# A change to a kernel

A Trainium2 kernel in Tile. Each change is traced through the code before it is run; then its result is given, and at the end why.

## The inputs

From the reference program:

~~~python
kernel_name = 'mk_flamingo_gated_d2_seqx_r4_8e3410'
~~~

The reference program's inputs, by name, type and shape:

~~~text
x: float32 [16, 100, 256]
ctx_1024: float32 [16, 361, 256]
g_xattn: float32 [2]
g_ffn: float32 [2]
L0_xattn_wq: float32 [256, 256]
L0_xattn_bq: float32 [256]
L0_xattn_wk: float32 [256, 256]
L0_xattn_bk: float32 [256]
L0_xattn_wv: float32 [256, 256]
L0_xattn_bv: float32 [256]
L0_xattn_wo: float32 [256, 256]
L0_xattn_bo: float32 [256]
L0_xattn_w1: float32 [256, 1024]
L0_xattn_b1: float32 [1024]
L0_xattn_w2: float32 [1024, 256]
L0_xattn_b2: float32 [256]
L0_xattn_g1: float32 [256]
L0_xattn_be1: float32 [256]
L0_xattn_g2: float32 [256]
L0_xattn_be2: float32 [256]
L0_ffn_gate_w: float32 [256, 8]
L0_ffn_gate_b: float32 [8]
L0_ffn_w1: float32 [8, 256, 512]
L0_ffn_b1: float32 [8, 512]
L0_ffn_w2: float32 [8, 256, 512]
L0_ffn_b2: float32 [8, 512]
L0_ffn_wg: float32 [8, 512, 512]
L0_ffn_bg: float32 [8, 512]
L0_ffn_w3: float32 [8, 512, 256]
L0_ffn_b3: float32 [8, 256]
L1_xattn_Wq_w: float32 [256, 256]
L1_xattn_Wq_b: float32 [256]
L1_xattn_Wk_w: float32 [256, 256]
L1_xattn_Wk_b: float32 [256]
L1_xattn_Wv_w: float32 [256, 256]
L1_xattn_Wv_b: float32 [256]
L1_xattn_Wo_w: float32 [256, 256]
L1_xattn_Wo_b: float32 [256]
L1_ffn_norm_scale: float32 [256]
L1_ffn_wg: float32 [256, 16]
L1_ffn_bg: float32 [16]
L1_ffn_w1: float32 [16, 256, 512]
L1_ffn_b1: float32 [16, 512]
L1_ffn_w2: float32 [16, 256, 256]
L1_ffn_b2: float32 [16, 256]
~~~

## The kernel

This version passes the check below. Parts that the changes do not touch are left out, as marked.

~~~python
from contextlib import ExitStack
import concourse.bass as bass
import concourse.tile as tile
from concourse import mybir
from concourse._compat import with_exitstack
F32 = mybir.dt.float32
I32 = mybir.dt.int32
SP = mybir.EngineType.SP
PE, DVE = mybir.EngineType.PE, mybir.EngineType.DVE
AF = mybir.ActivationFunctionType
ALU = mybir.AluOpType
AX = mybir.AxisListType
PSUM = bass.MemoryType.PSUM
P = 128
B, T, S, D = 16, 100, 361, 256
H, HD = 16, 16
GB = 2
GT = GB * T
PRE = [range(b, b + GB) for b in range(0, B, GB)]
POST = PRE[:-1] + [range(b, b + 1) for b in PRE[-1]]
QT = 4 * T
DFF0, DFF = 1024, 512
E0, K0 = 8, 2
E1, K1, I1 = 16, 4, 256
EPS = 1e-5
LIMIT, ALPHA = 7.0, 1.702
FAR = 3.0e38
NTOK = B * T
BLK = 256
REGION = -(-NTOK // BLK) * BLK
def more_of(ne, k):
    return (NTOK * k - ne) // BLK
def likely_of(ne, k):
    return -(-(2 * NTOK * k - ne * BLK) // (2 * BLK))
NM0, NM1 = more_of(E0, K0), more_of(E1, K1)
NL0, NL1 = likely_of(E0, K0), likely_of(E1, K1)
KCH = [(0, 128), (128, 128), (256, S - 256)]
ROWS = ["bv0", "bo0", "b2", "g1", "be1", "g2", "be2", "bv1", "bo1", "ns"]
COLS = {}
# ... lines 40 to 44 left out
NCOLS = _at
NSMALL = 4 + E0 + E1
# ... lines 47 to 77 left out
):
    nc = tc.nc
    cp = ctx.enter_context(tc.tile_pool(name="const", bufs=1))
    wp = ctx.enter_context(tc.tile_pool(name="weights", bufs=2))
    xtp = ctx.enter_context(tc.tile_pool(name="xt", bufs=3))
    actp = ctx.enter_context(tc.tile_pool(name="act", bufs=6))
    tok = ctx.enter_context(tc.tile_pool(name="tok", bufs=8))
    sm = ctx.enter_context(tc.tile_pool(name="small", bufs=3))
    ps1 = ctx.enter_context(tc.tile_pool(name="ps1", bufs=4, space=PSUM))
    def big_ps(name):
        return ps2.tile([P, 2, 512], F32, tag="big", name=name)
    def one_ps(name):
        return ps1.tile([P, 512], F32, tag="one", name=name)
    def one_big(name):
        return ps2.tile([P, 2, BLK], F32, tag="big", name=name)
    def act(name):
        return actp.tile([P, 4, QT], F32, tag="act", name=name)
    def half(name):
        return actp.tile([P, 4, GT], F32, tag="half", bufs=4, name=name)
# ... lines 97 to 100 left out
    def attention_turn(n):
        nonlocal kvp, ps2
        turn.close()
        ps2 = turn.enter_context(
            tc.tile_pool(name=f"ps2a{n}", bufs=2 - n, space=PSUM, reuse_waits="tile")
        )
        kvp = turn.enter_context(tc.tile_pool(name=f"kv{n}", bufs=2, reuse_waits="tile"))
        vpads.clear()
        maxes.clear()
        for m in range(2 + n):
            v = kvp.tile([P, 3, H, 32], F32, tag=f"v{m}", bufs=1, name=f"v{n}_{m}")
            if n == 0:
                t = kvp.tile([T, 4, 32], F32, tag=f"mx{m}", bufs=1, name=f"mx{m}")
# ... lines 114 to 118 left out
    def experts_turn(n):
        nonlocal blk, ps2, midp
        turn.close()
        if n == 0:
            midp = mid.enter_context(tc.tile_pool(name="mid", bufs=1))
        else:
            mid.close()
        ps2 = turn.enter_context(tc.tile_pool(name=f"ps2e{n}", bufs=2, space=PSUM, reuse_waits="tile"))
        blk = turn.enter_context(tc.tile_pool(name=f"block{n}", bufs=3, reuse_waits="tile"))
    xall = cp.tile([T, B, D], F32, tag="x", name="x")
    xs = [xall[:, b, :] for b in range(B)]
    nc.sync.dma_start(xall[:, 0:GB, :], x[0:GB].rearrange("b t d -> t b d"))
    col = cp.tile([P, NCOLS], F32, tag="col", name="col")
    nc.gpsimd.dma_start(col, cols)
    con = cp.tile([P, 2 * P + E0 * E0 + E1 * E1], F32, tag="con", name="con")
# ... lines 134 to 136 left out
    before = {
        E0: con[:, 2 * P : 2 * P + E0 * E0],
        E1: con[:, 2 * P + E0 * E0 : 2 * P + E0 * E0 + E1 * E1],
    }
    small = cp.tile([P, NSMALL], F32, tag="smallrow", name="smallrow")
    nc.gpsimd.dma_start(small, smalls.partition_broadcast(P))
    rowt = {}
    def spread_rows(first, last, queue):
        t = cp.tile([P, last - first, D], F32, tag=f"row{first}", name=f"row{first}")
        queue.dma_start(t, rows[first:last].partition_broadcast(P))
        for k in range(first, last):
            rowt[ROWS[k]] = t[:, k - first, :]
    spread_rows(0, 2, nc.gpsimd)
    spread_rows(6, 7, nc.gpsimd)
    eps = cp.tile([P, 1], F32, tag="eps", name="eps")
    nc.vector.memset(eps, EPS)
    mhalf = cp.tile([P, 1], F32, tag="mhalf", name="mhalf")
    nc.vector.memset(mhalf, -0.5)
    eps2 = cp.tile([P, 1], F32, tag="eps2", name="eps2")
    nc.vector.memset(eps2, EPS * EPS)
    def rw(name, n=T):
        return rowt[name][:n]
    def cl(name, k):
        s, n = COLS[name]
        assert k < n
        return col[:, s + k : s + k + 1]
    def loaded(pool, tag, w, shape, **how):
        t = pool.tile([P, *shape], F32, tag=tag, name=f"{tag}_0", **how)
        nc.sync.dma_start(t, w.rearrange("(c p) f -> p c f", p=P))
        return t
    def context(b, name):
        cx = (midp or kvp).tile([P, 2, S], F32, tag="ctx", bufs=2, name=f"ctx_{name}")
        dma = nc.sync.dma_start(cx, ctxT[b].rearrange("(c p) s -> p c s", p=P))
        return cx, dma
    def biases_16(t, name, queue):
        for c in range(2):
            for u in range(2):
                k = COLS[name][0] + 2 * c + u
                at_rows = cols[:, k : k + 1].rearrange("(i r) o -> i r o", r=32)[:, 0:HD]
                queue.dma_start(t[64 * u : 64 * u + 64, c : c + 1], at_rows)
    def packed(w, to):
        return to.rearrange("p c (h d) -> p c h d", d=HD), w.rearrange("p c (h r) -> p c h r", r=32)[:, :, :, 0:HD]
# ... lines 179 to 182 left out
    bias_16 = cp.tile([P, 2, 2], F32, tag="bias0", name="bias0_16")
# ... lines 184 to 188 left out
    wk_16 = wp.tile([P, 2, D], F32, tag="w3", name="wk0_16")
    nc.vector.tensor_copy(*packed(wk, wk_16))
    k_16 = [wp.tile([P, 2, S], F32, tag=t, name=f"k_16_{t}") for t in ("w1", "w2")]
    rest = wp.tile([P, 1024], F32, tag="w2", name="wq0_16")
# ... lines 193 to 195 left out
    q_16 = wp.tile([P, 2, 512], F32, tag="w1", name="q_16")
    q_16 = [q_16[:, m, 0 : 2 * GT].rearrange("p (c q) -> p c q", c=2) for m in range(2)]
    kts = [kvp.tile([P, 4, S], F32, tag=f"kt{m}", bufs=1, name=f"kt0_{m}") for m in range(2)]
    qzs = [half(f"q_0_{m}") for m in range(2)]
    hs = [half(f"h_0_{m}") for m in range(2)]
    wo = wp.tile([P, 2, D], F32, tag="wo", name="wo0", bufs=1)
    w1 = wp.tile([P, 2, DFF0], F32, tag="wg", name="fw1")
    w2 = wp.tile([P, DFF0 // P, D], F32, tag="wg", name="fw2")
    def load_others():
        nc.sync.dma_start(xall[:, GB : 2 * GB, :], x[GB : 2 * GB].rearrange("b t d -> t b d"))
        spread_rows(2, 6, nc.sync)
        wo_rows = wo0.rearrange("(c h r) f -> h r c f", c=2, h=8)
        for h in range(8):
            nc.sync.dma_start(wo[HD * h : HD * (h + 1)], wo_rows[h, 0:HD])
    def load_later():
        nc.sync.dma_start(w1, fw1.rearrange("(c p) f -> p c f", p=P))
        nc.sync.dma_start(w2, fw2.rearrange("(c p) f -> p c f", p=P))
        nc.sync.dma_start(xall[:, 2 * GB :, :], x[2 * GB :].rearrange("b t d -> t b d"))
        spread_rows(7, 9, nc.sync)
    g0 = cp.tile([P, 2, E0], F32, tag="gate0", name="gate0")
    nc.gpsimd.dma_start(g0, gate0.rearrange("(c p) e -> p c e", p=P))
    g1 = cp.tile([P, 2, E1], F32, tag="gate1", name="gate1")
    nc.gpsimd.dma_start(g1, gate1.rearrange("(c p) e -> p c e", p=P))
    nscol = cp.tile([P, 2], F32, tag="nscol", name="nscol")
# ... lines 220 to 222 left out
    b3 = cp.tile([E0, D], F32, tag="b3", name="b3")
    nc.gpsimd.dma_start(b3, mb3)
    b2e = cp.tile([E1, D], F32, tag="b2e", name="b2e")
    nc.gpsimd.dma_start(b2e, eb2)
    tg = cp.tile([P, 4], F32, tag="tg", name="tg")
    nc.scalar.activation(tg, small[:, 0:4], AF.Tanh)
    def gated_row(name):
        nc.vector.tensor_scalar(rw(name), rw(name), tg[:T, 0:1], None, ALU.mult)
    def counted(name, shape, pattern, base=0, channel=0):
        n = cp.tile(shape, I32, tag="counted", name=f"{name}_i")
        nc.gpsimd.iota(n, pattern=pattern, base=base, channel_multiplier=channel)
        f = cp.tile(shape, F32, tag=name, name=name)
        nc.gpsimd.tensor_copy(f, n)
        return f
    tokid = counted("tokid", [P, B], [[T, B]], channel=1)
    padid = counted("padid", [P, BLK // P], [[P, BLK // P]], base=NTOK, channel=1)
    steps = counted("steps", [P, REGION // BLK], [[BLK, REGION // BLK]])
    ordinal = counted("ordinal", [P, max(NM1, E1)], [[1, max(NM1, E1)]])
    earlier = counted("earlier", [T, T], [[1, T]], channel=-1)
    nc.gpsimd.tensor_scalar(earlier, earlier, 0.0, None, ALU.is_gt)
    ones = cp.tile([T, P], F32, tag="ones", name="ones")
    nc.gpsimd.memset(ones, 1.0)
    padrow = cp.tile([P, BLK // P, D + 1 + E1], F32, tag="padrow", name="padrow")
    nc.gpsimd.memset(padrow, 0.0)
    nc.gpsimd.tensor_copy(padrow[:, :, D], padid)
    class Experts:
        def __init__(self, layer, ne, k, nm, naccs, scale=None):
            self.layer, self.ne, self.k, self.nm, self.scale = layer, ne, k, nm, scale
            self.width = D + 1 + ne
            self.rows = tc.dram_tile([ne * REGION + BLK, self.width], F32, name=f"rows{layer}")
            self.accs = [tc.dram_tile([NTOK + BLK, D], F32, name=f"acc{layer}_{n}") for n in range(naccs)]
            self.firsts = counted(f"firsts{layer}", [P, ne], [[REGION, ne]], base=1)
            self.masks = cp.tile([T, B, ne], F32, tag=f"masks{layer}", name=f"masks{layer}")
            self.scatters, self.seen = [], None
        def cleared(self, e):
            h = BLK // P
            pad = padrow[:, :, : self.width]
            n = REGION // BLK if e < self.ne else 1
            at = self.rows[e * REGION : e * REGION + n * BLK, :]
            at = at.rearrange("(r h p) c -> p h r c", p=P, h=h)
            return [
                nc.sync.dma_start(at[:, m], pad[:, m, None, :].to_broadcast([P, n, self.width])) for m in range(h)
            ]
        def zeroed(self):
            return [
                nc.sync.dma_start(
                    acc[0:NTOK, :].rearrange("(r p) d -> p r d", p=64),
                    padrow[:64, 0, None, :D].to_broadcast([64, NTOK // 64, D]),
                )
                for acc in self.accs[1:]
            ]
        def based(self, b):
            nc.sync.dma_start(self.accs[0][b * T : (b + 1) * T, :], xs[b])
        def sums(self, n, bs):
            return self.accs[n][bs.start * T : bs.stop * T, :].rearrange("(b t) d -> t b d", t=T)
        def noted(self, bs, rest, name):
            if self.seen is None:
                self.seen = sm.tile([T, GB, self.ne], F32, tag=f"seen{self.layer}", name=f"seen{self.layer}")
                nc.vector.memset(self.seen[:, 0, :], 0.0)
            t = self.seen
            self.seen = sm.tile([T, GB, self.ne], F32, tag=f"seen{self.layer}", name=f"seen_{name}")
            n = len(bs)
            for j in range(n):
                to = t[:, j + 1, :] if j + 1 < n else self.seen[:, 0, :]
                nc.vector.scalar_tensor_tensor(to, rest[:, j, :], -FAR, t[:, j, :], ALU.is_equal, ALU.add)
            return t
        def placed(self, bs, seen, name):
            ne, k, n = self.ne, self.k, len(bs)
            pp = one_ps(f"place_{name}")
            flat = "p j e -> p (j e)"
# ... lines 293 to 305 left out
            toi = sm.tile([T, GB, k], I32, tag="toi", name=f"toi_{name}")
# ... lines 307 to 322 left out
        def planned(self):
            ne, nm, layer = self.ne, self.nm, self.layer
            pc = one_ps(f"count{layer}")
            sums = sm.tile([T, ne], F32, tag="sums", bufs=1, name=f"sums{layer}")
            nc.vector.tensor_reduce(sums, self.masks.rearrange("p b e -> p e b"), AX.X, ALU.add)
            nc.tensor.matmul(pc[:, :ne], ones, sums, start=True, stop=True)
            cnt = blk.tile([P, ne], F32, tag="cnt", bufs=1, name=f"cnt{layer}")
            nc.vector.tensor_copy(cnt, pc[:, :ne])
            def work(name, *dims):
                n = 1
                for d in dims:
                    n *= d
                t = act(name).rearrange("p a q -> p (a q)")[:, :n]
                if len(dims) == 1:
                    return t
                return t.rearrange("p (a b) -> p a b", a=dims[0])
            ns = REGION // BLK - 1
            w = work(f"w0_{layer}", ne, ns)
            nc.vector.tensor_tensor(
                w,
                cnt[:, :, None].to_broadcast([P, ne, ns]),
                steps[:, None, 1:].to_broadcast([P, ne, ns]),
                ALU.is_gt,
            )
            nblk = blk.tile([P, ne], F32, tag="nblk", bufs=1, name=f"nblk{layer}")
# ... lines 348 to 355 left out
            lo = blk.tile([P, ne], F32, tag="lo", bufs=1, name=f"lo{layer}")
            nc.vector.tensor_reduce(lo, w, AX.X, ALU.add)
            hi = blk.tile([P, ne], F32, tag="hi", bufs=1, name=f"hi{layer}")
            nc.vector.tensor_tensor(hi, lo, nblk, ALU.add)
            self.of = of = blk.tile([P, nm, ne], F32, tag=f"of{layer}", bufs=1, name=f"of{layer}")
# ... lines 361 to 366 left out
            tab = blk.tile([P, 2 * nm + 1], F32, tag=f"tab{layer}", bufs=1, name=f"tab{layer}")
# ... lines 368 to 374 left out
            some = blk.tile([P, nm], F32, tag="some", bufs=1, name=f"some{layer}")
# ... lines 376 to 380 left out
            self.tab = cp.tile([1, 2 * nm + 1], I32, tag=f"tabi{layer}", name=f"tabi{layer}")
            nc.vector.tensor_copy(self.tab, tab[0:1])
        def value(self, at, most, engines):
            return nc.values_load(
                self.tab[0:1, at : at + 1], engines=engines, min_val=0, max_val=most,
                skip_runtime_bounds_check_because="computed from counts: an expert, a row, a count of blocks",
            )
        def fetched(self, i):
# ... lines 389 to 394 left out
            xg = blk.tile([P, 2, self.width], F32, tag="xg", bufs=4, name=f"xg{self.layer}_{i}")
# ... lines 396 to 398 left out
            for sent in self.scatters:
                tc.add_manual_dep(
# ... lines 401 to 405 left out
        def opened(self, i, xg):
# ... lines 407 to 409 left out
            else:
                w = blk.tile([P, 2, ne], F32, tag="wsel", name=f"wsel_{name}")
                of = self.of[:, i - ne, None, :].to_broadcast([P, 2, ne])
                nc.vector.tensor_tensor(w, xg[:, :, D + 1 :], of, ALU.mult)
                gt = blk.tile([P, 2], F32, tag="gt", name=f"bgt_{name}")
                nc.vector.tensor_reduce(gt, w, AX.X, ALU.add)
            ids = blk.tile([P, 2], I32, tag="ids", bufs=6, name=f"ids_{name}")
# ... lines 417 to 422 left out
            xt = blk.tile([P, 2, BLK], F32, tag="bxt", name=f"bxt_{name}")
# ... lines 424 to 431 left out
        def biases(self, i, names, nf):
            ne, ns = self.ne, len(names)
            at = COLS[names[0]][0]
            every = col[:, at : at + ns * ne * nf].rearrange("p (s e f) -> p s e f", s=ns, e=ne)
            if i < ne:
                return lambda s, f: every[:, s, i, f : f + 1]
            w = blk.tile([P, ns, nf, ne], F32, tag="bsel", name=f"bsel{self.layer}_{i}")
            of = self.of[:, i - ne, None, None, :].to_broadcast([P, ns, nf, ne])
            nc.vector.tensor_tensor(w, every.rearrange("p s e f -> p s f e"), of, ALU.mult)
            t = blk.tile([P, ns, nf], F32, tag="bias", name=f"bias{self.layer}_{i}")
            nc.vector.tensor_reduce(t, w, AX.X, ALU.add)
            return lambda s, f: t[:, s, f : f + 1]
        def closed(self, i, py, gt, ids):
            name = f"{self.layer}_{i}"
            y = blk.tile([P, 2, D], F32, tag="by", bufs=6, name=f"by_{name}")
# ... lines 447 to 450 left out
            for h in range(2):
                added = nc.gpsimd.indirect_dma_start(
                    out=self.accs[i % len(self.accs)][:, :],
                    out_offset=bass.IndirectOffsetOnAxis(ap=ids[:, h : h + 1], axis=0),
                    in_=y[:, h, :],
# ... lines 456 to 461 left out
    def normed(tiles, outs, name):
        n = len(tiles)
        st = sm.tile([T, n, 6], F32, tag="st", name=f"st_{name}")
        mv = sm.tile([T, n, 2], F32, tag="mv", name=f"mv_{name}")
# ... lines 466 to 468 left out
        rs = sm.tile([T, n], F32, tag="rs", name=f"rs_{name}")
# ... lines 470 to 474 left out
    def transposed(t, xt, j, name):
        pt = one_ps(f"tr_{name}")
        ptv = pt[:, 0 : 2 * T].rearrange("p (c q) -> p c q", c=2)
        for c in range(2):
            nc.tensor.transpose(ptv[:, c, :], t[:, c * P : (c + 1) * P], ident[:T, :T])
        nc.scalar.copy(xt[:, :, j * T : (j + 1) * T], ptv)
    def padded(to, t):
        for j in range(8):
            i, u = j % 4, j // 4
            last = nc.sync.dma_start(to[32 * i : 32 * i + HD, u::2], t[HD * j : HD * j + HD])
        return last
    def all_of(steps):
        while True:
            try:
                next(steps)
            except StopIteration as end:
                return end.value
    STOP = object()
    def weave_all(main, fills, loose, ratio):
# ... lines 494 to 506 left out
        rest = []
        for steps in parked + queue:
            if any(steps is f for f in fills):
                for _ in steps:
                    pass
            else:
                rest.append(steps)
        return rest
    def weave(main, fills, loose, ratio, due=0.0):
        queue, parked = [*loose, *fills], []
        for t in chain((0.0,), main):
            queue, parked = parked + queue, []
            due += 1.8 if t is None else ratio * t
            while due > 0 and queue:
                t = next(queue[0], STOP)
                if t is STOP:
                    queue.pop(0)
                elif t is None:
                    parked.append(queue.pop(0))
                else:
                    due -= t
        queue = parked + queue
        while any(steps is f for f in fills for steps in queue):
            queue = [steps for steps in queue if next(steps, STOP) is not STOP]
        return queue
    def keys0(b):
        kc, cx = k_16[b % 2], at[b]["cx"]
        at[b]["kt"] = kts[b % 2]
        for c in range(2):
            ps = one_ps(f"kps_0_{b}_{c}")
            for hc in range(2):
                nc.tensor.matmul(
                    ps[:, :S], wk_16[:, hc, c * P : (c + 1) * P], cx[:, hc, :], start=(hc == 0), stop=(hc == 1)
                )
            nc.scalar.activation(kc[:, c, :], ps[:, :S], AF.Identity, bias=bias_16[:, 0, c : c + 1])
            yield 1.4
    def placed0(b):
        return padded(kts[b % 2], k_16[b % 2])
    def values0(b):
        me, cx = at[b], at[b].pop("cx")
        me["vp"] = vp = vpads[b % len(vpads)]
        for kc, (k0, kn) in enumerate(KCH):
            ps = one_ps(f"vps_0_{b}_{kc}")
# ... lines 550 to 589 left out
    def routed(ex, g, xt, gw, bias0, gate):
        ne, k, name = ex.ne, ex.k, f"{ex.layer}_{g}"
        bs = POST[g]
        n = len(bs)
        pl = one_ps(f"lg_{name}")
        def part(i):
            return pl[:T, i * n * ne : (i + 1) * n * ne].rearrange("p (j e) -> p j e", j=n)
# ... lines 597 to 607 left out
        best = sm.tile([T, GB, 8], F32, tag="best", name=f"best_{name}")[:, :n]
# ... lines 609 to 619 left out
        top = sm.tile([T, GB], F32, tag="top", name=f"top_{name}")[:, :n]
# ... lines 621 to 623 left out
        gates = sm.tile([T, GB, ne], F32, tag="gates", name=f"gates_{name}")[:, :n]
# ... lines 625 to 628 left out
    def add_biases(gates, bias, ne, g, name):
        pt = one_ps(f"gt_{name}")
        bs = POST[g]
        n = len(bs)
        for j in range(n):
            nc.tensor.transpose(pt[:ne, j * T : (j + 1) * T], gates[:, j, :], ident[:T, :T])
        gt = sm.tile([E1, GT], F32, tag="gt", name=f"gt_{name}", bufs=2)
# ... lines 636 to 671 left out
        more = ex.value(2 * ex.nm, ex.nm, mybir.ALL_ENGINES)
        with tc.If(more > likely):
            run(range(ex.ne + likely, ex.ne + ex.nm))
    qts, xns = {}, {}
    starts, hiddens = {}, {}
    def prepare0(g):
        bs = PRE[g]
        ts = [tok.tile([T, D], F32, tag="xn", bufs=8, name=f"xn0_{b}") for b in bs]
        yield from normed([xs[b] for b in bs], ts, f"a0_{g}")
        xns.update(zip(bs, ts))
    def start0(g):
        while PRE[g][0] not in xns:
            yield None
        xt = xtp.tile([P, 2, GT], F32, tag="xt", name=f"xt0_{g}")
        for j, b in enumerate(PRE[g]):
            transposed(xns[b], xt, j, f"a0_{b}")
            nc.gpsimd.tensor_tensor(xns[b], xns[b], rw("bo0"), ALU.add)
            nc.gpsimd.tensor_tensor(xs[b], xs[b], rw("be2"), ALU.add)
            yield 0.4
        ps, to = one_ps(f"qps_0_{g}"), q_16[g % 2]
        for c in range(2):
            for hc in range(2):
                nc.tensor.matmul(
                    ps[:, c * GT : (c + 1) * GT], wq_16[:, hc, c * P : (c + 1) * P], xt[:, hc, :],
                    start=(hc == 0), stop=(hc == 1),
                )
            nc.scalar.activation(to[:, c, :], ps[:, c * GT : (c + 1) * GT], AF.Identity, bias=bias_16[:, 1, c : c + 1])
            yield 0.8
        padded(qzs[g % 2], to)
    def query(b):
        return qzs[b // GB % 2][:, :, b % GB * T : (b % GB + 1) * T]
    def maxima0(b):
        name, me = f"0_{b}", at[b]
        kt, q, mx = me["kt"], query(b), maxes[b % 2]
        for c in range(4):
            ps = [big_ps(f"mx_{name}_{c}_{pr}") for pr in range(2)]
            for i in range(4):
                r = 32 * i
                nc.tensor.matmul(
                    ps[i // 2][:T, i % 2, :S], q[r : r + 32, c, :], kt[r : r + 32, c, :], start=True, stop=True
                )
            for pr in range(2):
                nc.vector.tensor_reduce(
                    mx[:, 2 * pr : 2 * pr + 2, HD + c], ps[pr][:T, :, :S], AX.X, ALU.max
                )
            yield 1.0
    def lowered0(b):
        name, me = f"0_{b}", at[b]
        pm = one_ps(f"mt_{name}")
        nc.tensor.transpose(pm[:, :T], maxes[b % 2].rearrange("p i r -> p (i r)"), ident[:T, :T])
        me["qf"] = qf = kvp.tile([P, 4, T], F32, tag="qf", name=f"qf_{name}")
        nc.vector.tensor_tensor(qf, query(b), pm[:, None, :T].to_broadcast([P, 4, T]), ALU.subtract)
        yield 0.2
    def scores0(b):
        name, me = f"0_{b}", at[b]
        me["es"] = es = []
        for kc, (_, kn) in enumerate(KCH):
            e = act(f"e_{name}_{kc}")
            ps = scores(me["kt"], me["qf"], kc, name)
            for pr in range(2):
                nc.scalar.activation(
                    e[:kn, 2 * pr : 2 * pr + 2, :], ps[pr][:kn, :, :QT], AF.Exp, scale=HD**-0.5
                )
            yield 1.0
            es.append(e)
    def weighted0(b):
        name, me = f"0_{b}", at[b]
        po = yield from weighted(me["es"], me["vp"], name)
        me["ct"] = ct = kvp.tile([P, QT], F32, tag="ct", name=f"ct_{name}")
        nc.scalar.copy(ct, po[:, :QT])
    def divided0(b):
        name, ct = f"0_{b}", at[b]["ct"]
        pd = one_ps(f"den_{name}")
        nc.tensor.matmul(pd[:, :QT], spread, ct, start=True, stop=True)
        rd = kvp.tile([P, 4, T], F32, tag="qf", name=f"rd_{name}")
        rd = rd.rearrange("p c q -> p (c q)")
        nc.vector.reciprocal(rd, pd[:, :QT])
        nc.vector.tensor_tensor(ct, ct, rd, ALU.mult)
        to, ct = ct_16[b % 2], ct.rearrange("p (c q) -> p c q", c=4)
        for j in range(8):
            i, u = j % 4, j // 4
            nc.sync.dma_start(to[HD * j : HD * j + HD], ct[32 * i : 32 * i + HD, u::2])
        yield 0.7
    def projected0(b):
        pj = one_ps(f"op_0_{b}")[:T, :D]
        for c in range(2):
            nc.tensor.matmul(pj, ct_16[b % 2][:, c, :], wo[:, c, :], start=(c == 0), stop=(c == 1))
        nc.vector.tensor_tensor(xns[b], pj, xns[b], ALU.add)
        at[b] = None
        yield 1.7
    ffns, routes, settling = {}, {}, {}
    def normalised0(g):
        bs = POST[g]
        while at[bs[-1]] is not None:
            yield None
        ys = [tok.tile([T, D], F32, tag="y", bufs=5, name=f"y0_{b}") for b in bs]
        yield from normed([xns[b] for b in bs], ys, f"b0_{g}")
        for y in ys:
            nc.gpsimd.tensor_tensor(y, y, rw("g1"), ALU.mult)
            nc.gpsimd.tensor_tensor(y, y, rw("be1"), ALU.add)
        hiddens[g] = ys
    def hidden0(g):
        ys = hiddens.pop(g)
    def hidden0(g):
        while g not in hiddens:
            yield None
        ys = hiddens.pop(g)
        yt = xtp.tile([P, 2, GT], F32, tag="xt", name=f"yt0_{g}")
        n = len(ys)
        for j in range(n):
            transposed(ys[j], yt, j, f"b0_{POST[g][j]}")
            nc.gpsimd.tensor_tensor(ys[j], ys[j], rw("b2"), ALU.add)
            yield 0.4
        for f in range(8):
            ps = one_ps(f"h0_{g}_{f}")
            for hc in range(2):
                nc.tensor.matmul(
                    ps[:, : n * T],
                    w1[:, hc, f * P : (f + 1) * P],
                    yt[:, hc, : n * T],
                    start=(hc == 0),
                    stop=(hc == 1),
                )
            nc.scalar.activation(hs[f // 4][:, f % 4, : n * T], ps[:, : n * T], AF.Relu, bias=cl("b1", f))
            yield 0.8
        ffns[g] = ys
    def ffn0(g):
        while g not in ffns:
            yield None
        bs = POST[g]
        ys = ffns.pop(g)
        if len(bs) == 1:
            ps = one_ps(f"f0_{g}")[:T, :D]
            for f in range(8):
                nc.tensor.matmul(ps, hs[f // 4][:, f % 4, 0:T], w2[:, f, :], start=(f == 0), stop=(f == 7))
                if f % 4 == 3:
                    yield 1.7
            nc.vector.tensor_tensor(ys[0], ps, ys[0], ALU.add)
        else:
            ps = one_ps(f"f0_{g}")[:, : 2 * GT].rearrange("p (c q) -> p c q", c=2)
            for c in range(2):
                for f in range(8):
                    nc.tensor.matmul(
                        ps[:, c, :], w2[:, f, c * P : (c + 1) * P], hs[f // 4][:, f % 4, :], start=(f == 0), stop=(f == 7)
                    )
                    if f % 4 == 3:
                        yield 1.5
            ft = xtp.tile([P, 2, GT], F32, tag="xt", name=f"ft0_{g}")
            nc.scalar.copy(ft, ps)
            yield None
            for j, y in enumerate(ys):
                pt = one_ps(f"ft0_{g}_{j}")
                for c in range(2):
                    nc.tensor.transpose(pt[:T, c * P : (c + 1) * P], ft[:, c, j * T : (j + 1) * T], ident)
                nc.vector.tensor_tensor(y, pt[:T, :D], y, ALU.add)
                yield 0.4
        settling[g] = ys
    def settle0(g):
        while g not in settling:
            yield None
        bs, ys = POST[g], settling.pop(g)
        yield from normed(ys, ys, f"c0_{g}")
        for j, b in enumerate(bs):
            nc.gpsimd.tensor_tensor(ys[j], ys[j], rw("g2"), ALU.mult)
            nc.gpsimd.tensor_tensor(xs[b], xs[b], ys[j], ALU.add)
        yield None
        yield None
        rows = [tok.tile([T, ex0.width], F32, tag="xr", bufs=6, name=f"xr0_{b}") for b in bs]
        yield from normed([xs[b] for b in bs], [t[:, :D] for t in rows], f"m0_{g}")
        routes[g] = rows
    def route0(g):
        while g not in routes or g and (g - 1, 0) not in routes:
            yield None
        rows = routes[g]
        xt = xtp.tile([P, 2, GT], F32, tag="xt", name=f"xt1_{g}")
        for j, b in enumerate(POST[g]):
            transposed(rows[j], xt, j, f"m0_{b}")
            yield 0.4
        routes[g] = rows, *(yield from routed(ex0, g, xt, g0, 4, 2))
        routes[g, 0] = True
    def send0(g):
        while g not in routes or len(routes[g]) != 3:
            yield None
        bs = POST[g]
        rows, gates, seen = routes.pop(g)
        toi = yield from ex0.placed(bs, seen, f"0_{g}")
        for j, b in enumerate(bs):
            for _ in ex0.sent(b, rows[j], gates[:, j, :], toi[:, j, :]):
                pass
        yield from add_biases(gates, b3, E0, g, f"m0_{g}")
        for b in bs:
            ex0.based(b)
    def chain(*steps):
        for n in steps:
            yield from n
    def turn_of(groups, n, steps, s):
        for g, bs in enumerate(groups):
            if bs[-1] + n == s:
                return steps(g)
        return None
    with tc.manual_schedule(engines={PE, DVE}):
        all_of(keys0(0))
        all_of(prepare0(0))
        s0 = COLS["bk0"][0]
        nc.vector.tensor_copy(kts[0], col[:, s0 : s0 + 4, None].to_broadcast([P, 4, S]))
        first = placed0(0)
        gated_row("be2")
        for m in range(2):
            nc.gpsimd.memset(qzs[m], 0.0)
        all_of(start0(0))
        load_others()
        for m, engine in enumerate((nc.vector, nc.gpsimd)):
            engine.memset(vpads[m], 0.0)
            engine.memset(vpads[m][:, :, :, HD : HD + 1], 1.0)
            engine.memset(maxes[m], 0.0)
        nc.vector.tensor_copy(kts[1], col[:, s0 : s0 + 4, None].to_broadcast([P, 4, S]))
        gated_row("g2")
        all_of(prepare0(1))
        for c in range(2):
            nc.vector.tensor_scalar(g1[:, c, :], g1[:, c, :], nscol[:, c : c + 1], None, ALU.mult)
        loose = []
        for s in range(B + 1):
            first, second, fill1, fill2 = [], [], [], []
            if 0 <= s - 1 < B:
                first.append(scores0(s - 1))
            if 0 <= s - 2 < B - 1:
                fill1.append(divided0(s - 2))
            if s + 1 < B:
                fill1.append(keys0(s + 1))
            if s < B:
                fill1.append(values0(s))
            loose = weave(chain(*first), [chain(*fill1)], loose, 2.2, 0.7)
            if s + 1 < B:
                placed0(s + 1)
            if s + 2 < B:
                at[s + 2]["cx"], last = context(s + 2, f"0_{s + 2}")
                if s == 0:
                    load_later()
                cleared = []
                for n in (2 * s, 2 * s + 1):
                    if n < E0:
                        cleared += ex0.cleared(n)
                    elif n < E0 + E1:
                        cleared += ex1.cleared(n - E0)
                if s == E0 // 2:
                    cleared += ex0.cleared(E0) + ex1.cleared(E1) + ex0.zeroed() + ex1.zeroed()
                for dma in cleared:
                    tc.add_manual_dep(
                        dma.ins, last.ins.name,
                        mybir.DependencyInfo(mybir.DependencyClass.NoSync, mybir.DependencyReason.SCHED_ONLY),
                        reason="what the attention needs comes first",
                    )
            if s < B:
                second.append(maxima0(s))
            if 0 <= s - 1 < B:
                second.append(weighted0(s - 1))
            if s == B:
                second += [divided0(s - 1), projected0(s - 1)]
            if s < B:
                second.append(lowered0(s))
            loose += filter(None, [turn_of(POST, 2, normalised0, s), turn_of(PRE, -4, prepare0, s)])
            fill2 = [
                projected0(s - 2) if 0 <= s - 2 < B else None,
                turn_of(POST, 5, send0, s),
                turn_of(POST, 3, ffn0, s),
                turn_of(PRE, -2, start0, s),
                turn_of(POST, 4, route0, s),
                turn_of(POST, 2, hidden0, s),
            ]
            loose = weave(chain(*second), [*filter(None, fill2)], loose, 2.2)
            loose += [settle0(g) for g in settling]
        g = len(POST) - 1
        last = (f(g) for f in (normalised0, hidden0, ffn0, settle0, route0, send0))
        left = [ffn0(g - 1), settle0(g - 1), route0(g - 2), route0(g - 1), send0(g - 2), send0(g - 1)]
        weave(chain(*last), left, loose, 0.3)
    experts_turn(0)
    NF = DFF // P
    m0 = [{} for _ in range(E0 + NM0)]
    def load0(i):
        one, m0[i]["xg"] = ex0.fetched(i)
        w1 = wp.tile([P, 2, DFF], F32, tag="w1", name=f"mw1_{i}")
        nc.sync.dma_start(w1, mw1[one].rearrange("o (c p) f -> p (o c) f", p=P))
        w2 = wp.tile([P, 2, DFF], F32, tag="w2", name=f"mw2_{i}")
        nc.sync.dma_start(w2, mw2[one].rearrange("o (c p) f -> p (o c) f", p=P))
        wg = wp.tile([P, NF, DFF], F32, tag="wg", name=f"mwg_{i}")
        nc.sync.dma_start(wg, mwg[one].rearrange("o (c p) f -> p (o c) f", p=P))
        w3 = wp.tile([P, NF, D], F32, tag="w3", name=f"mw3_{i}")
        nc.sync.dma_start(w3, mw3[one].rearrange("o (c p) f -> p (o c) f", p=P))
        m0[i]["w"] = w1, w2, wg, w3
    def open0(i):
        me = m0[i]
        me["xt"], me["gt"], me["ids"] = ex0.opened(i, me["xg"])
        me["bias"] = ex0.biases(i, ("m1", "m2", "mg"), NF)
    def in0(i):
        me = m0[i]
        xt, bias = me["xt"], me["bias"]
        w1, w2, _, _ = me["w"]
        me["z"] = z = act(f"z_{i}")
        for pr in range(2):
            pa = one_big(f"pa_{i}_{pr}")
            pb = one_big(f"pb_{i}_{pr}")
            for w, ps in ((w1, pa), (w2, pb)):
                for ff in range(2):
                    f = 2 * pr + ff
                    for hc in range(2):
                        nc.tensor.matmul(
                            ps[:, ff, :], w[:, hc, f * P : (f + 1) * P], xt[:, hc, :], start=(hc == 0), stop=(hc == 1)
                        )
            for ff in range(2):
                f = 2 * pr + ff
                nc.scalar.activation(z[:, f, :BLK], pa[:, ff, :], AF.Identity, bias=bias(0, f))
                nc.vector.scalar_tensor_tensor(
                    z[:, f, :BLK], pb[:, ff, :], bias(1, f), z[:, f, :BLK], ALU.add, ALU.mult
                )
    def mid0(i):
        me = m0[i]
        z, wg, bias = me["z"], me["w"][2], me["bias"]
        me["s"] = s = act(f"s_{i}")
        for pr in range(2):
            ps = one_big(f"pg_{i}_{pr}")
            for ff in range(2):
                f = 2 * pr + ff
                for k in range(NF):
                    nc.tensor.matmul(
                        ps[:, ff, :], wg[:, k, f * P : (f + 1) * P], z[:, k, :BLK], start=(k == 0), stop=(k == NF - 1)
                    )
                nc.scalar.activation(s[:, f, :BLK], ps[:, ff, :], AF.Silu, bias=bias(2, f))
    def out0(i):
        me = m0[i]
        s, w3 = me["s"], me["w"][3]
        ps = one_ps(f"py_{i}")
        for h in range(2):
            for k in range(NF):
                nc.tensor.matmul(
                    ps[:, h * D : (h + 1) * D],
                    s[:, k, h * P : (h + 1) * P],
                    w3[:, k, :],
                    start=(k == 0),
                    stop=(k == NF - 1),
                )
        ex0.closed(i, ps, me["gt"], me["ids"])
        m0[i] = None
    bias1 = midp.tile([P, 2, 2], F32, tag="bias1", name="bias1")
    for n, name in enumerate(("bq1", "bk1")):
        biases_16(bias1[:, n, :], name, nc.gpsimd)
    which = midp.tile([P, 2], I32, tag="which", name="which")
    nc.gpsimd.iota(which, pattern=[[HD, 2]], base=0, channel_multiplier=1)
    nc.vector.tensor_scalar(which, which, HD, None, ALU.bitwise_and)
    mine = midp.tile([P, 2], F32, tag="mine", name="mine")
    nc.vector.tensor_scalar(mine, which, 0.0, None, ALU.is_equal)
    bias_q = midp.tile([P, 2, 2], F32, tag="bias_q", name="bias_q")
    for par in range(2):
        nc.vector.tensor_scalar(bias_q[:, par, :], bias1[:, 0, :], mine[:, par : par + 1], None, ALU.mult)
    w_l1 = {}
    def meanwhile():
        wo = wp.tile([P, 4, D], F32, tag="wo", name="wo1", bufs=1)
        for name, tag, w in (("wk", "w2", wk1), ("wq", "w1", wq1)):
            t = wp.tile([P, 2, 2 * D], F32, tag=tag, name=f"{name}1")
            nc.sync.dma_start(t, w.rearrange("(c p) f -> p c f", p=P))
            w_l1[name] = to = midp.tile([P, 2, D], F32, tag=f"{name}_16", name=f"{name}_16")
            nc.gpsimd.tensor_copy(*packed(t, to))
        nc.sync.dma_start(wo[:, 2:4, :], wv1.rearrange("(c p) f -> p c f", p=P))
        wo_rows = wo1.rearrange("(c h r) f -> h r c f", c=2, h=8)
        for h in range(8):
            nc.sync.dma_start(wo[HD * h : HD * (h + 1), 0:2, :], wo_rows[h, 0:HD])
        w_l1["wv"], w_l1["wo"] = wo[:, 2:4, :], wo[:, 0:2, :]
        w_l1["cx"] = [context(b, f"1_{b}")[0] for b in range(2)]
    in_blocks(ex0, NL0, load0, open0, (in0, mid0, out0), meanwhile)
    for bs in (slice(0, 2), slice(2, 4), slice(4, 8), slice(8, 12), slice(12, 16)):
        nc.sync.dma_start(xall[:, bs, :], ex0.sums(0, bs))
    attention_turn(1)
    wq, wk, wv, wo = (w_l1[n] for n in ("wq", "wk", "wv", "wo"))
    at = [{} for _ in range(B)]
    starts = {}
    def scaled(to, t, by, plus):
        nc.scalar.activation(to, t, AF.Identity, bias=plus, scale=by)
    def norms1(post, pre):
        outs = [] if post is None else POST[post]
        ins = [] if pre is None else PRE[pre]
        no, ni = len(outs), len(ins)
        name = f"{post}_{pre}"
        while any(at[b] for b in outs):
            yield None
        st = sm.tile([T, 2 * GB, 6], F32, tag="st1", name=f"st1_{name}")
        mv = sm.tile([T, 2 * GB, 2], F32, tag="mv1", name=f"mv1_{name}")
        for j, b in enumerate([*outs, *ins]):
            nc.vector.bn_stats(st[:, j, :], xs[b])
            nc.vector.bn_aggr(mv[:, j, :], st[:, j, :])
        rs = sm.tile([T, 3 * GB], F32, tag="rs1", name=f"rs1_{name}")
        if no:
            nc.scalar.activation(rs[:, 0:no], mv[:, 0:no, 1], AF.Sqrt, bias=eps2[:T], scale=1.0 + EPS)
        nc.scalar.activation(rs[:, no : 2 * no + ni], mv[:, : no + ni, 1], AF.Sqrt, bias=eps[:T])
        yield None
        nc.vector.reciprocal(rs[:, : 2 * no + ni], rs[:, : 2 * no + ni])
        nb = sm.tile([T, 3 * GB], F32, tag="nb1", name=f"nb1_{name}")
        if no:
            in_turn(nc.gpsimd.tensor_tensor(nb[:, 0:no], mv[:, 0:no, 0], rs[:, 0:no], ALU.mult))
        in_turn(nc.gpsimd.tensor_tensor(
            nb[:, no : 2 * no + ni], mv[:, : no + ni, 0], rs[:, no : 2 * no + ni], ALU.mult
        ))
        in_turn(nc.gpsimd.tensor_scalar(nb[:, : 2 * no + ni], nb[:, : 2 * no + ni], -1.0, None, ALU.mult))
        if no:
            by = sm.tile([T, 2, GB], F32, tag="by1", name=f"by1_{name}")
            in_turn(nc.gpsimd.tensor_scalar(by[:, 0, :no], rs[:, no : 2 * no], tg[:T, 3:4], 1.0, ALU.mult, ALU.add))
            in_turn(nc.gpsimd.tensor_scalar(by[:, 1, :no], nb[:, no : 2 * no], tg[:T, 3:4], None, ALU.mult))
            routes[post] = ns = []
            for j, b in enumerate(outs):
                t = tok.tile([T, ex1.width], F32, tag="xr", bufs=6, name=f"xr1_{b}")
                scaled(t[:, :D], xs[b], rs[:, j : j + 1], nb[:, j : j + 1])
                scaled(xs[b], xs[b], by[:, 0, j : j + 1], by[:, 1, j : j + 1])
                ns.append(t)
        if ni:
            starts[pre] = ts = []
            for j, b in enumerate(ins, 2 * no):
                t = tok.tile([T, D], F32, tag="xn", bufs=8, name=f"xn2_{b}")
                scaled(t, xs[b], rs[:, j : j + 1], nb[:, j : j + 1])
                ts.append(t)
    def start1(g):
        while g not in starts:
            yield None
        yield None
        xt = xtp.tile([P, 2, GT], F32, tag="xt", name=f"xt2_{g}")
        for j, t in enumerate(starts.pop(g)):
            transposed(t, xt, j, f"a1_{PRE[g][j]}")
            yield 0.5
        yield None
        qts[g] = qt = half(f"q_1_{g}").rearrange("p (c u) z -> p c (u z)", u=2)
        for c in range(2):
            pc = one_ps(f"qps_1_{g}_{c}")[:, :GT]
            for hc in range(2):
                nc.tensor.matmul(pc, wq[:, hc, c * P : (c + 1) * P], xt[:, hc, :], start=(hc == 0), stop=(hc == 1))
            for par in range(2):
                nc.scalar.activation(
                    qt[:, c, par : 2 * GT : 2], pc, AF.Identity,
                    bias=bias_q[:, par, c : c + 1], scale=mine[:, par : par + 1],
                )
            yield 1.5
    def keys_values1(b):
        name, me = f"1_{b}", at[b]
        cx = me.pop("cx")
        me["kt"] = kt = kvp.tile([P, 2, S], F32, tag="kt", name=f"kt_{name}")
        for c in range(2):
            ps = one_ps(f"kps_{name}_{c}")
            for hc in range(2):
                nc.tensor.matmul(ps[:, :S], wk[:, hc, c * P : (c + 1) * P], cx[:, hc, :], start=(hc == 0), stop=(hc == 1))
            nc.scalar.activation(kt[:, c, :], ps[:, :S], AF.Identity, bias=bias1[:, 1, c : c + 1])
            yield 1.4
        me["vp"] = vp = vpads[b % len(vpads)]
        for kcs in ((0, 1), (2,)):
            ps = one_ps(f"vps_{name}_{kcs[0]}").rearrange("p (k d) -> p k d", d=D)
            kn = KCH[kcs[0]][1]
            for n, kc in enumerate(kcs):
                k0, _ = KCH[kc]
                for hc in range(2):
                    nc.tensor.matmul(
                        ps[:kn, n, :], cx[:, hc, k0 : k0 + kn], wv[:, hc, :], start=(hc == 0), stop=False
                    )
                nc.tensor.matmul(ps[:kn, n, :], ones[0:1, :kn], rw("bv1", 1), start=False, stop=True)
                yield 1.5
            n = len(kcs)
            nc.scalar.copy(
                vp[:kn, kcs[0] : kcs[0] + n].rearrange("p k (j a) (t d) -> p (k j) (a t) d", a=2, t=2)[:, :, 0:4:3, :],
                ps[:kn, :n, :].rearrange("p k (j a d) -> p (k j) a d", a=2, d=HD),
            )
    tails, sending, pooled = [], [], []
    def in_turn(inst, scatter=False):
        for other in pooled[:1] if scatter else pooled:
            tc.add_manual_dep(
                inst.ins, other.ins.name,
                mybir.DependencyInfo(mybir.DependencyClass.NoSync, mybir.DependencyReason.SCHED_ONLY),
                reason="the order of GpSimd's work",
            )
        if not scatter:
            pooled.clear()
        pooled.append(inst)
    def send_some(most):
        while sending and most:
            dma = next(sending[0], None)
            if dma is None:
                sending.pop(0)
            else:
                in_turn(dma, scatter=True)
                most -= 1
    def softmax_tail(b, e, t, kn, name):
        hs = sm.tile([P, T], F32, tag="hs", name=f"hs_{name}")
        nc.vector.tensor_reduce(
            hs[:kn], t[:kn].rearrange("p g (q a) -> p q g a", a=2), AX.XY, ALU.add
        )
        nc.vector.reciprocal(hs[:kn], hs[:kn])
        ev = e[:kn].rearrange("p g (q a) -> p g q a", a=2)
        in_turn(nc.gpsimd.tensor_tensor(ev, ev, hs[:kn, None, :, None].to_broadcast([kn, 8, T, 2]), ALU.mult))
    def scores1(b):
# ... lines 1164 to 1167 left out
        for kc, (k0, kn) in enumerate(KCH):
            ps = ps2.tile([P, 8, 256], F32, tag="four", name=f"sc_{name}_{kc}")
# ... lines 1170 to 1179 left out
            mm = sm.tile([P, T], F32, tag="mm", name=f"mm_{name}_{kc}")
# ... lines 1181 to 1191 left out
            if kc != 2:
                t = sm.tile([P, 4, 2 * T], F32, tag="pairs", bufs=2, name=f"pairs_{name}_{kc}")
# ... lines 1194 to 1200 left out
    def weighted1(b):
# ... lines 1202 to 1220 left out
        me["ct"] = ct = kvp.tile([P, 2, T], F32, tag="ct", name=f"ct_{name}")
        nc.scalar.copy(ct, po[:, : 2 * T].rearrange("p (c q) -> p c q", c=2))
    def projected1(b):
        yield None
        ct, ps = at[b]["ct"], one_ps(f"op_1_{b}")
        for c in range(2):
            nc.tensor.matmul(ps[:T, :D], ct[:, c, :], wo[:, c, :], start=(c == 0), stop=False)
        nc.tensor.matmul(ps[:T, :D], ones[0:1, :T], rw("bo1", 1), start=False, stop=True)
        nc.vector.scalar_tensor_tensor(xs[b], ps[:T, :D], tg[:T, 1:2], xs[b], ALU.mult, ALU.add)
        at[b] = None
        yield 1.1
    def route1(g):
        while g not in routes:
            yield None
        yield None
        rows = routes[g]
        xt = xtp.tile([P, 2, GT], F32, tag="xt", name=f"xt3_{g}")
        for j, b in enumerate(POST[g]):
            transposed(rows[j], xt, j, f"m1_{b}")
            yield 0.5
        yield None
        routes[g] = rows, *(yield from routed(ex1, g, xt, g1, 4 + E0, 3))
    def send1(g):
        bs = POST[g]
        yield None
        while len(routes[g]) != 3:
            yield None
        rows, gates, seen = routes.pop(g)
        toi = yield from ex1.placed(bs, seen, f"1_{g}")
        for j, b in enumerate(bs):
            sending.append(ex1.sent(b, rows[j], gates[:, j, :], toi[:, j, :]))
        yield from add_biases(gates, b2e, E1, g, f"m1_{g}")
        for b in bs:
            ex1.based(b)
    with tc.manual_schedule(engines={PE, DVE}):
# ... lines 1256 to 1262 left out
        for s in range(B + 4):
            main, fills = [], []
            norms = turn_of(POST, 2, lambda g: (g,), s), turn_of(PRE, -4, lambda g: (g,), s)
            norms = norms1(*((g or (None,))[0] for g in norms)) if any(norms) else None
            loose += filter(None, [turn_of(POST, 3, route1, s), turn_of(POST, 4, send1, s)])
            if s < B:
                main.append(scores1(s))
# ... lines 1270 to 1272 left out
                if 0 <= s - 2 < B:
                    fills.append(projected1(s - 2))
                fills += [norms, turn_of(PRE, -3, start1, s)]
                if 0 <= s - 1 < B:
                    fills.append(weighted1(s - 1))
# ... lines 1278 to 1286 left out
            if s >= B:
                for left in loose:
                    all_of(left)
                loose = []
                send_some(GB * K1)
    experts_turn(1)
    m1 = [{} for _ in range(E1 + NM1)]
    def load1(i):
        one, m1[i]["xg"] = ex1.fetched(i)
        w1 = wp.tile([P, 2, 2, I1], F32, tag="w1", name=f"ew1_{i}")
        nc.sync.dma_start(w1, ew1[one].rearrange("o (c p) a f -> p (o c) a f", p=P))
        w2 = wp.tile([P, 2, D], F32, tag="w3", name=f"ew2_{i}")
        nc.sync.dma_start(w2, ew2[one].rearrange("o (c p) f -> p (o c) f", p=P))
        m1[i]["w"] = w1, w2
    def open1(i):
        me = m1[i]
        me["xt"], me["gt"], me["ids"] = ex1.opened(i, me["xg"])
        me["bias"] = ex1.biases(i, ("ea", "eb"), 2)
# ... lines 1305 to 1361 left out
    def headed(w):
        r = np.zeros((*w.shape[:-1], H, 32), f)
        r[..., :HD] = w.reshape(*w.shape[:-1], H, HD)
        return r.reshape(*w.shape[:-1], H * 32)
    def column(v):
        return v.reshape(-1, P).T
    def key_bias(v):
        r = column(headed(v)).copy()
        for c in range(4):
            r[HD + c :: 32, c] = 1.0
        return r
# ... lines 1373 to 1417 left out
def kernel(**inputs):
# ... lines 1419 to 1423 left out
    for name, v in _arrays(inputs).items():
        v = np.ascontiguousarray(v)
        arrays[f"in_{name}"] = v
        args.append(nc.dram_tensor(f"in_{name}", v.shape, mybir.dt.from_np(v.dtype), kind="ExternalInput").ap())
    args.append(nc.dram_tensor("out_x", (B, T, D), F32, kind="ExternalOutput").ap())
# ... lines 1429 to 1433 left out
~~~

## The check

Each version is built for the chip and then run in the instruction-level simulator with its race detector on. The run must end, and the outputs must be finite and agree with the reference within bounds. A version can fail by a data race, a semaphore race, a deadlock, NaN or inf, wrong values, a read of memory that it has not written, or a refusal by the build. The simulator fills memory that was never written with NaN and refuses most reads of bytes that still belong to an earlier tile. Tile gives a tile its slot at its first write; tiles of one tag take their slots in the order in which the code first writes them, while other ready work may be reordered; a deadlock over slots is found when the kernel is built. The race detector takes semaphore waits and drains, with what follows from them, as order. Queue order serves between TensorE's matmuls and transposes, except in the row-tile case below; on another engine it does not order a compute instruction's write after an earlier compute instruction's read, whatever the distance. It also counts as data races, when nothing orders them, two engines on one PSUM bank and 32-partition quadrant, reads included; two matmuls from different row tiles of one tiling mode into one bank and quadrant; and two Pool instructions in which different Q7 cores both read or both write the same 16 partitions, the cores being counted from each operand's start partition. A wait on an engine's compute instruction covers its earlier compute instructions. Most reads of SBUF or PSUM bytes last written under another tensor's name are refused, padding included.

## Change 1, to the kernel above

~~~diff
--- before.py
+++ after.py
@@ -869,6 +869,8 @@
             if bs[-1] + n == s:
                 return steps(g)
         return None
+    def later(n, steps, s):
+        return turn_of(POST[:-3], n + 1, steps, s) or turn_of([[-9]] * (len(POST) - 3) + POST[-3:], n, steps, s)
     with tc.manual_schedule(engines={PE, DVE}):
         all_of(keys0(0))
         all_of(prepare0(0))
@@ -932,11 +934,11 @@
             loose += filter(None, [turn_of(POST, 2, normalised0, s), turn_of(PRE, -4, prepare0, s)])
             fill2 = [
                 projected0(s - 2) if 0 <= s - 2 < B else None,
-                turn_of(POST, 5, send0, s),
-                turn_of(POST, 3, ffn0, s),
+                later(5, send0, s),
+                later(3, ffn0, s),
                 turn_of(PRE, -2, start0, s),
-                turn_of(POST, 4, route0, s),
-                turn_of(POST, 2, hidden0, s),
+                later(4, route0, s),
+                later(2, hidden0, s),
             ]
             loose = weave(chain(*second), [*filter(None, fill2)], loose, 2.2)
             loose += [settle0(g) for g in settling]
~~~

### Trace

1. Hunk 1 adds `later(n, steps, s)`: `POST[:-3]` is offered at `n + 1`, else a list of dummies `[-9]` followed by `POST[-3:]` is offered at `n`. Hunk 2 sends `send0` (5), `ffn0` (3), `route0` (4) and `hidden0` (2) through `later`. Affected by the timing: `hs`, tags `y`, `xr`, `seen` and `gates`, and the DRAM tiles `rows0` and `acc0_*`. No shape or pool size changes.

2. Group numbering. `PRE` has 8 pairs. `POST` has 9 groups: g0..g6 are pairs with last batches 1, 3, ..., 13, g7 is {14}, g8 is {15}. `POST[:-3]` is g0..g5, so `enumerate` gives true indices. The second list has 6 dummies, so its last three have indices 6, 7, 8. A dummy matches only at s = n - 9, at most -4. The numbering is right.

3. Can the `or` hide a match? The first list's latest trip is 11 + n + 1 = 12 + n, and the second's earliest is 13 + n. They never share s, and a generator object is truthy, so nothing is hidden.

4. The trips by hand; the loop is `for s in range(B + 1)`, thus s = 0..16.
- `hidden0`: g0 at 4, g3 at 10, g5 at 14, g6 at 15, g7 at 16; g8 (17) comes from `last`.
- `ffn0`: g0 at 5, g5 at 15, g6 at 16; g7 (17) is in `left`, g8 in `last`.
- `route0`: g0 at 6, g5 at 16; g6 (17) and g7 are in `left`, g8 in `last`.
- `send0`: g0 at 1 + 6 = 7, g3 at 13, g4 at 9 + 6 = 15, g5 at 11 + 6 = 17; g6 would be at 18.

5. Is g5's send picked up after the loop? With g = 8, `left = [ffn0(g - 1), settle0(g - 1), route0(g - 2), route0(g - 1), send0(g - 2), send0(g - 1)]` holds sends for g6 and g7, and `last` holds the one for g8. Before the change g5 went at 11 + 5 = 16, inside the loop. Now `send0(5)` is never created, and the leftover `routes[5]` raises nothing in the printed code.

6. Does the earlier part still hold? `hs`: `hidden0(5)` fills it at s = 14. At s = 15 `fill2` lists `ffn0(5)` before `hidden0(6)`, and the `yield None` in `ffn0` comes after its last matmul on `hs`, so the reads are issued before the overwrite. The same holds at 16 for g6 and g7. Issue order is only that; the cross-engine waits are Tile's.

7. Tag `y`, 5 slots: `normalised0(g)` is queued at last+2, g+1 at last+4, g+2 at last+6. `settling[g]` is set at last+4 and `settle0(g)` joins `loose` at the end of that trip, ahead of `normalised0(g+2)`. Four tiles are normally live. Tag `xr`, 6 slots: g5..g8 give 2+2+1+1 = 6, which fits even if none were released. No slot cycle shows.

8. What does `send0(5)` alone write? It runs `placed`, `sent`, `add_biases` and `ex0.based(b)` for b = 10, 11. `based` does `nc.sync.dma_start(self.accs[0][b * T : (b + 1) * T, :], xs[b])`, so rows 1000..1199 of `acc0_0` lose their only initial write. Could `zeroed` cover them? It loops over `self.accs[1:]`, leaving `accs[0]` out. Could scatters? Tokens 1000..1199 are never placed in `rows0`; `cleared` fills that store with pad rows whose id, from `padid`, is NTOK or more. The bodies of `sent` and `closed` are partly left out, but an accumulating scatter onto unwritten bytes would give no finite value either.

9. Who reads them? `nc.sync.dma_start(xall[:, bs, :], ex0.sums(0, bs))` with `slice(8, 12)` reads rows 800..1199, half of them never written and so NaN-filled. It overwrites `xs[10]` and `xs[11]`. In layer 1, `norms1` runs `bn_stats` on them, and `projected1` and `ex1.based` carry them on towards the output. No later line restores those batches.

10. Which symptom is first? The root is a DRAM read of unwritten bytes; it shows as NaN data. Pad scatters already target rows past NTOK of `accs[0]`, which no printed line initialises, so DMA contact with such DRAM does not appear to be refused by itself. That favours NaN being met in `xall` and layer 1 over a refused read, though the two are close.

11. Weighing: the omitted `send0(5)` is certain on every schedule, and steps 6 and 7 show no race or slot cycle before it. The forecast is a failure with NaN in batches 10 and 11 after the first expert layer, with an unwritten-memory report as the second candidate.

Verdict before the run: it produces NaN or inf (chance of passing: 3 in 100).

### Result

The version produced NaN or inf.

~~~text
NonfiniteError: acc0_0_180 has 51200 nan elements, 50%
~~~

## Trying a fix

Steps 5, 8 and 9 of the trace hold: `send0(5)` is never created. The 51200 NaN elements of `acc0_0_180` are its 200 rows of 256, and 50% is their share of the 400 rows read with `slice(8, 12)`. The list `left` has to supply that call.

~~~diff
--- before.py
+++ after.py
@@ -945,5 +945,7 @@
         g = len(POST) - 1
         last = (f(g) for f in (normalised0, hidden0, ffn0, settle0, route0, send0))
-        left = [ffn0(g - 1), settle0(g - 1), route0(g - 2), route0(g - 1), send0(g - 2), send0(g - 1)]
+        left = [
+            ffn0(g - 1), send0(g - 3), settle0(g - 1), route0(g - 2), route0(g - 1), send0(g - 2), send0(g - 1)
+        ]
         weave(chain(*last), left, loose, 0.3)
     experts_turn(0)
~~~

With g = 8 every group is now sent once. `ffn0(7)` stays first, so its reads of `hs` are issued before `hidden0(8)` in the main chain overwrites them. `send0(5)` stands before `route0(7)`, whose new `seen` tile needs the slot that group 5 still reads. The added `one` tiles may sit across yields among four PSUM slots, and left-out bodies of `normed` and `placed` decide the pacing; a slot cycle is the main risk, though a smaller one than success. Chance of passing: 80 in 100.

The patched version passed the check.

The run confirms that creating `send0(5)` removes the NaN; the patched version was not run on a chip. The patch cures the fault and gives up nothing of the change. The forecast's slot cycle rested on left-out bodies of `normed` and `placed`. That `ffn0(7)` stands first in `left` does not by itself put its reads of `hs` before the writes of `hidden0(8)`: the two are woven, and their order also rests on what `loose` holds and on the yields of `normed`, which are left out. "The list `left` has to supply that call" is too strong: `later` could keep g5 at its old trips, at the price of its delay; that was not tried.

## Why change 1 failed

The deciding rule comes from the check: memory that was never written is NaN. Every group therefore needs its `send0`, because `ex0.based(b)` is the initial write of that batch's rows in `accs[0]`. Before the change the trip at 16 still offered g5's, and `left` and `last` held those of g6 to g8. A chip would be harmed as well (not run): by the code, the two batches get neither base nor expert contributions, whatever bytes that DRAM holds.

The trace in hindsight. The forecast of the trace was right. Steps 4 and 5 decided it, and steps 8 and 9 found the rows and the load that likely reports them. Step 10 is false in detail: it favoured "NaN being met in `xall` and layer 1", while the message names `acc0_0`, the DRAM source of that load, before layer 1. The result settles its doubt between a refused read and NaN. Step 8 rested partly on the left-out bodies of `sent` and `closed`, and said so. The trace named no second fault, and the patched version showed none.

To carry over. When a software-pipelined stage is delayed by a trip, recompute the last trip of every group against the loop's end, and check that the hand-written epilogue list creates each stage that no longer fits.
